# A change to a kernel

A Trainium2 kernel in raw Bass. Each change is traced through the code before it is run; then its result is given, and at the end why.

## The inputs

From the reference program:

~~~python
kernel_name = 'mk_flamingo_gated_d1_seqx_r4_f5b802'
~~~

The reference program's inputs, by name, type and shape:

~~~text
x: float32 [4, 512, 512]
ctx_512: float32 [4, 512, 128]
g_xattn: float32 [1]
g_ffn: float32 [1]
L0_xattn_Wq: float32 [128, 128]
L0_xattn_Wk: float32 [128, 128]
L0_xattn_gamma_raw: float32 []
L0_ffn_gate_w: float32 [8, 512]
L0_ffn_w1: float32 [8, 1024, 512]
L0_ffn_w2: float32 [8, 512, 1024]
L0_ffn_w3: float32 [8, 1024, 512]
~~~

## The kernel

This version passes the check below. Parts that the changes do not touch are left out, as marked.

~~~python
from contextlib import ExitStack
import concourse.bass as bass
from concourse import mybir
F32 = mybir.dt.float32
F32R = mybir.dt.float32r
BF16 = mybir.dt.bfloat16
F16 = mybir.dt.float16
I8 = mybir.dt.int8
I32 = mybir.dt.int32
U32 = mybir.dt.uint32
ALU = mybir.AluOpType
ACT = mybir.ActivationFunctionType
AX = mybir.AxisListType
P = 128
B, N, D = 4, 512, 512
TOKENS = B * N
TB = N // P
TILES = B * TB
HALF = TILES // 2
KTH = int(N * 0.3)
SIM_SCALE = 1.0 / (32.0 ** 0.5 * 4.0)
EPS = 1e-5
E, I = 8, 1024
DC = D // P
IC = I // P
COLS = 512
PAIR = 2 * TB
PICKS = 2 * PAIR
EARLY, WRITTEN = 1, 2
PER = TOKENS // P + EARLY
PLACES = E * PER
REGION = PER * P
META, TOKEN, SCALE, SHIFT = D, D + E, D + E + 1, D + E + 2
ROW = D + E + 3
GROUPS, OPS, OPW = 3, 4, 1024
SEARCH = 4
ON_VECTOR = 3
WINDOW = 8
AIM = KTH - (WINDOW + 1) / 2
NEWTON = 180.5
BIG = 3.0e38
WORK_END = 2064
SCRATCH = TB * N + 2 * N
WARM = 10
MOST_BLOCKS = 2 * TOKENS // P + E + WRITTEN
def build(nc, x, xT, ctxT, wq_rows, wk_rows, gateT, weights, gains, out):
    found = nc.dram_tensor("found", (P + TOKENS, ROW), F32).ap()
# ... lines 48 to 53 left out
    with stack:
        def sb(name, shape, dt=F32, on=stack):
            return on.enter_context(nc.sbuf_tensor(name, shape, dt))
        def sem(name):
            return stack.enter_context(nc.semaphore(name))
        raw = sb("raw", [P, GROUPS, OPS * OPW])
# ... lines 60 to 73 left out
        part1 = ExitStack()
        front = sb("front", [P, TILES * N + 4096 + WORK_END], F32, part1)
        S = front[:, 0:TILES * N].rearrange("p (t n) -> p t n", n=N)
        work = front[:, TILES * N:TILES * N + 4096 + WORK_END]
        xb = sb("xb", [P, B, TB, D], F32, part1)
        scratch = sb("scratch", [P, SCRATCH], F32, part1)
        wq = sb("wq", [P, P], F32, part1)
        wk = sb("wk", [P, P], F32, part1)
        gate_w = sb("gate_w", [P, DC, E], F32, part1)
        gate_c = sb("gate_c", [P, DC, E], F32, part1)
        row_sum = sb("row_sum", [P, TILES], F32, part1)
        minus_mean = sb("minus_mean", [P, B, TB], F32, part1)
        spread = sb("spread", [P, TILES], F32, part1)
        gap = sb("gap", [P, PAIR], F32, part1)
        upper = sb("upper", [P, P], BF16, part1)
        ones_b = sb("ones_b", [P, P], BF16, part1)
        ones_f = sb("ones_f", [P, 1], F32, part1)
        gain_in = sb("gain_in", [P, 3], F32, part1)
        gain = sb("gain", [P, 6], F32, part1)
        tanh_x, gamma, tanh_f, c1, c2, neg_c1 = (gain[:, k:k + 1] for k in range(6))
        small = sb("small", [P, 16], F32, part1)
        sim_mv = sb("sim_mv", [P, TILES, 2], F32, part1)
        sim_sd = sb("sim_sd", [P, TILES], F32, part1)
        half_pow = sb("half_pow", [P, TILES], F32, part1)
        rsqrt_pow = sb("rsqrt_pow", [P, TB], F32, part1)
        low = sb("low", [P, TILES, 2], F32, part1)
# ... lines 100 to 111 left out
        rank8 = sb("rank8", [P, TILES, 8], F32, part1)
        pick = sb("pick", [P, TILES, 8], F32, part1)
        thr = sb("thr", [P, TILES], F32, part1)
        settled = sb("settled", [P, 1], F32, part1)
        settled_i = sb("settled_i", [P, 1], I32, part1)
        max8 = sb("max8", [P, 8], F32, part1)
        ln_stats = sb("ln_stats", [P, TB, 6], F32, part1)
        ln_mv = sb("ln_mv", [P, B, TB, 2], F32, part1)
        ln_v = sb("ln_v", [P, 2, B, TB], F32, part1)
        ln_r = sb("ln_r", [P, 2, B, TB], F32, part1)
        ln_m = sb("ln_m", [P, 2, B, TB], F32, part1)
        ln_s = sb("ln_s", [P, B, TB], F32, part1)
        ln_o = sb("ln_o", [P, 2, B, TB], F32, part1)
        score, place = top8[:, 0:PAIR, :], top8[:, PAIR:2 * PAIR, :]
        best = sb("best", [P, PAIR, 8], F32, part1)
# ... lines 127 to 134 left out
        before = sb("before", [P, 3, E], BF16, part1)
# ... lines 136 to 160 left out
        xtile = sb("xtile", [P, ROW])
        xT_hi = sb("xT_hi", [P, DC, P], F32R)
        xT_lo = sb("xT_lo", [P, DC, P], F32R)
        act_g = sb("act_g", [P, 2, COLS])
        h = sb("h", [P, 2, COLS])
# ... lines 166 to 172 left out
        ctx_sb = work[:, 0:2048].rearrange("p (b n) -> p b n", b=B)
        base_score = wk[:, :].rearrange("p (t e) -> p t e", e=E)
        wqk = scratch[:, 0:P]
        ones = scratch[:, P:2 * P]
        sim_stats = scratch[:, 2 * P:2 * P + 6 * TILES].rearrange("p (b i s) -> p b i s", b=B, s=6)
        pad = scratch[:, 512:512 + ROW]
        xT_in_raw = [raw[:, 1, DC * N * k:DC * N * (k + 1)].rearrange("p (c n) -> p c n", c=DC) for k in range(2)]
        QT = [work[:, 2048 + N * k:2048 + N * (k + 1)] for k in range(2)]
        flags = [work[:, 3072 + 256 * k:3328 + 256 * k].bitcast(BF16) for k in range(ON_VECTOR)]
        signs = [work[:, 3840 + 128 * k:3968 + 128 * k].bitcast(I8) for k in range(2 * (HALF - ON_VECTOR))]
        IN_WORK = (4096 + WORK_END) // N
        masked = [work[:, N * k:N * (k + 1)] for k in range(IN_WORK)]
        masked += [scratch[:, N * k:N * (k + 1)] for k in range(TILES - IN_WORK)]
        below = [raw[:, 2, 128 * k:128 * (k + 1)].bitcast(I8) for k in range(TILES)]
        left_over = masked[TILES - 1]
        A = [work[:, 2048 * k:2048 * (k + 1)].rearrange("p (i n) -> p i n", i=TB) for k in range(2)]
        routing = [scratch, xb[:, 2:4, :, :].rearrange("p b i n -> p (b i n)")]
        SLOTS = PICKS * P // 2
        in_slot = [r[:, 0:SLOTS].bitcast(F16).rearrange("p (m s) -> p m s", s=P) for r in routing]
        in_column = [r[:, SLOTS:SLOTS + PICKS * PLACES // 2].bitcast(F16).rearrange("p (m c) -> p m c", m=PICKS) for r in routing]
# ... lines 193 to 196 left out
        token_i = meta[:, :, :, TOKEN - D].bitcast(I32)
        even = [S[:, TB * k:TB * (k + 1), :] for k in (0, 1, 2, 1)]
        bank = [stack.enter_context(nc.psum_tensor(f"bank{k}", [P, COLS], F32)) for k in range(8)]
        GATE, UP, Y_BANK, X_BANK = (0, 2), (1, 3), 7, 6
        H_BANK = (4, 5)
        X_FIRST = 0
        base_ps = bank[7][:, 256:256 + TILES * E].rearrange("p (t e) -> p t e", e=E)
        gate_ps = bank[6][:, 64:64 + E]
        settled_ps = bank[6][0:1, 64:65]
        scores_ps = [bank[k][:, 128:128 + PAIR * E].rearrange("p (i e) -> p i e", e=E) for k in (7, 5)]
        rank_ps = [bank[k][:, 0:PAIR * E].rearrange("p (i e) -> p i e", e=E) for k in (7, 5)]
        early_ps = bank[7][:, PAIR * E:PAIR * E + 1]
        total_ps = bank[5][:, PAIR * E:PAIR * E + E]
        early_row_ps = bank[7][:, 96:98]
        turned_ps = [bank[k][0:E, :] for k in (4, 6, 4, 6)]
        rows_ps = bank[6][:, 0:PLACES]
        wqk_in, gate_in, gain_in_s = sem("wqk_in"), sem("gate_in"), sem("gain_in_s")
        ctx_in = [sem(f"ctx_in{b}") for b in range(B)]
        x_in = [sem(f"x_in{b}") for b in range(B)]
        xT_in = [sem(f"xT_in{b}") for b in range(B)]
        raw_in = [sem(f"raw_in{q}") for q in range(GROUPS)]
        raw_in_0 = [sem(f"raw_in_0_{q}") for q in range(GROUPS)]
# ... lines 219 to 223 left out
        probe_set = [sem("probe_set0"), sem("probe_set1")]
        act_counted = [sem("act_counted0"), sem("act_counted1")]
        probe_final, masked_set = sem("probe_final"), sem("masked_set")
        top8_set, half_counted, all_counted = sem("top8_set"), sem("half_counted"), sem("all_counted")
        settled_set, settled_mm, thr_set = sem("settled_set"), sem("settled_mm"), sem("thr_set")
        gains_act, gains_set = sem("gains_act"), sem("gains_set")
        ln1_stats, base_set = sem("ln1_stats"), sem("base_set")
        ln1_set, ln2_set, pads_in, blank_in = sem("ln1_set"), sem("ln2_set"), sem("pads_in"), sem("blank_in")
        sig_set, A_set, AA_mm, x1_set = sem("sig_set"), sem("A_set"), sem("AA_mm"), sem("x1_set")
        x1_stored = [sem(f"x1_stored{b}") for b in range(B)]
        x1_found, meta_found = [sem(f"x1_found{b}") for b in range(B)], [sem(f"meta_found{q}") for q in range(2)]
        scores_mm, meta_set = sem("scores_mm"), sem("meta_set")
        turned_mm, turned_out = sem("turned_mm"), sem("turned_out")
        gate_sums, gate_set, base_mm, base_out, even_out = sem("gate_sums"), sem("gate_set"), sem("base_mm"), sem("base_out"), sem("even_out")
        ones_set, mean_set, spread_set = sem("ones_set"), sem("mean_set"), sem("spread_set")
        lead_set, share_set, mask_set, rank_mm = sem("lead_set"), sem("share_set"), sem("mask_set"), sem("rank_mm")
# ... lines 240 to 251 left out
        def entry(eng, row, e, least, most):
            return eng.value_load(table[0:1, bass.ds(e + row * E, 1)], min_val=least, max_val=most)
        def blocks(eng, e):
            first = entry(eng, 0, e, 0, MOST_BLOCKS - 1)
            end = entry(eng, 1, e, 1, MOST_BLOCKS)
            return eng.Fori(first, end)
        block = stack.enter_context(nc.Block())
        @block.sync
        def _(sp):
            sp.dma_start(wq[:, :], wq_rows).then_inc(wqk_in, 16)
            sp.dma_start(wk[:, :], wk_rows).then_inc(wqk_in, 16)
            for b in range(B):
                sp.dma_start(ctx_sb[:, b, :], ctxT[:, b, :]).then_inc(ctx_in[b], 16)
            sp.dma_start(gate_w[:, :, :], gateT).then_inc(gate_in, 16)
            for b in range(B):
                sp.dma_start(xb[:, b, :, :], x_tiles[b]).then_inc(x_in[b], 16)
            def load_xT(b):
                sp.dma_start(xT_in_raw[b % 2], xT[b]).then_inc(xT_in[b], 16)
            load_xT(0)
            load_xT(1)
            sp.dma_start(raw[:, 0, :], w_groups[0, 0]).then_inc(raw_in_0[0], 16)
            sp.wait_ge(consts, 1)
            sp.dma_start(found[P + PAIR * P:P + TOKENS, :].rearrange("(i p) d -> p i d", p=P),
                         pad.unsqueeze(1).to_broadcast([P, PAIR, ROW])).then_inc(blank_in, 16)
            for b in range(2, B):
                sp.wait_ge(base_mm, b - 1)
                load_xT(b)
            sp.wait_ge(base_mm, B)
            sp.dma_start(raw[:, 1, :], w_groups[0, 1]).then_inc(raw_in_0[1], 16)
            sp.wait_ge(all_counted, 1)
            sp.dma_start(raw[:, 2, :], w_groups[0, 2]).then_inc(raw_in_0[2], 16)
            def store_x1(b):
                sp.wait_ge(x1_set, TB * (b + 1))
                if b >= 2:
                    sp.wait_ge(blank_in, 16)
                sp.dma_start(found_x[b], xb[:, b, :, :]).then_inc(x1_found[b], 16)
                sp.dma_start(out_tiles[b], xb[:, b, :, :]).then_inc(x1_stored[b], 16)
            def store_meta(q):
                sp.wait_ge(meta_set, q + 1)
                sp.dma_start(found_meta[q], meta[:, 2 * q:2 * q + 2, :, :].rearrange("p b i n -> p (b i) n")).then_inc(meta_found[q], 16)
            store_x1(0)
            store_x1(1)
            store_meta(0)
            store_x1(2)
            store_x1(3)
            store_meta(1)
            def next_weights(e):
                for q in range(GROUPS):
                    sp.wait_ge(lo_set[q], OPS * e + OPS)
                    sp.dma_start(raw[:, q, :], w_groups[bass.ds(e + 1, 1), q, :, :].squeeze(0)).then_inc(raw_in[q], 16)
            next_weights(0)
            with sp.Fori(1, E - 1) as e:
                next_weights(e)
        @block.gpsimd
        def _(pool):
            nc.gpsimd.memset(half_pow[:, :], 0.5)
            nc.gpsimd.memset(rsqrt_pow[:, :], -0.5)
            nc.gpsimd.memset(ident[:, :], 0.0)
            nc.gpsimd.memset(no_shift[:, :], 0)
            nc.gpsimd.memset(upper[:, :], 1.0)
            nc.gpsimd.memset(ones_b[:, :], 1.0)
            nc.gpsimd.memset(ones_f[:, :], 1.0)
            nc.gpsimd.memset(pad, 0.0)
            nc.gpsimd.memset(before[:, 0, :], 0.0)
            nc.gpsimd.memset(ones, 1.0).then_inc(ones_set, 1)
            nc.gpsimd.iota(rank8[:, :, :], [[0, TILES], [1, 8]], 1, 0, allow_small_or_imprecise_dtypes=True)
            nc.gpsimd.iota(expert_no[:, :], [[1, E]], 0, 0, allow_small_or_imprecise_dtypes=True)
            nc.gpsimd.iota(region_row[:, :, :], [[0, PAIR], [REGION, E]], 0, 0, allow_small_or_imprecise_dtypes=True)
            nc.gpsimd.iota(token_i, [[P, TILES]], 0, 1)
# ... lines 321 to 334 left out
            pool.drain()
            nc.gpsimd.memset(small[:, 0:1], 0.0).then_inc(consts, 1)
            pool.wait_ge(consts, 1)
            pool.dma_start(out[TOKENS:TOKENS + P, :], pad[:, 0:D]).then_inc(y_added, 16)
# ... lines 339 to 345 left out
            steps = [0]
            def then(instruction):
                steps[0] += 1
                instruction.then_inc(pool_step, 1)
                pool.wait_ge(pool_step, steps[0])
            def base_scales(b):
                pool.wait_ge(ln1_stats, b + 1)
                then(nc.gpsimd.tensor_scalar(ln_v[:, 0, b, :], ln_mv[:, b, :, 1], EPS, 1.0, ALU.add, ALU.mult))
                then(nc.gpsimd.tensor_tensor(ln_r[:, 0, b, :], ln_v[:, 0, b, :], rsqrt_pow[:, :], ALU.pow))
                then(nc.gpsimd.tensor_tensor(ln_m[:, 0, b, :], ln_r[:, 0, b, :], ln_mv[:, b, :, 0], ALU.mult))
                nc.gpsimd.tensor_scalar(ln_s[:, b, :], ln_r[:, 0, b, :], c1, 1.0, ALU.mult, ALU.add)
                nc.gpsimd.tensor_scalar(ln_o[:, 0, b, :], ln_m[:, 0, b, :], neg_c1, 1.0, ALU.mult, ALU.mult).then_inc(ln1_set, 1)
            def row_scales(b):
                pool.wait_ge(spread_set, b + 1)
                then(nc.gpsimd.tensor_scalar(ln_v[:, 1, b, :], spread[:, TB * b:TB * (b + 1)], 1.0 / D, EPS, ALU.mult, ALU.add))
                then(nc.gpsimd.tensor_tensor(meta[:, b, :, SCALE - D], ln_v[:, 1, b, :], rsqrt_pow[:, :], ALU.pow))
                nc.gpsimd.tensor_tensor(meta[:, b, :, SHIFT - D], meta[:, b, :, SCALE - D], minus_mean[:, b, :], ALU.mult).then_inc(ln2_set, 1)
            def columns_of(q):
# ... lines 364 to 368 left out
            def gather(at):
                nc.gpsimd.indirect_dma_start(
                    xtile[:, :], None, found, bass.IndirectOffsetOnAxis(ap=at, axis=0),
                    bounds_check=P + TOKENS - 1, oob_is_err=True,
                ).then_inc(xtile_in, 16)
            pool.wait_ge(gains_set, 1)
            for b in range(B):
                base_scales(b)
                pool.drain()
                for i in range(TB):
                    nc.gpsimd.tensor_scalar(xb[:, b, i, :], xb[:, b, i, :], ln_s[:, b, i:i + 1],
                                            ln_o[:, 0, b, i:i + 1], ALU.mult, ALU.add).then_inc(base_set, 1)
            row_scales(0)
            row_scales(1)
# ... lines 383 to 405 left out
            def add_blocks(e):
                with blocks(pool, e) as g:
                    add_y(g)
# ... lines 409 to 425 left out
        def _(pe):
            pe.wait_ge(wqk_in, 32)
            nc.tensor.matmul(bank[7][:, 0:P], wq[:, :], wk[:, :], start=True, stop=True).then_inc(wqk_mm, 1)
            def project(b):
                pe.wait_ge(ctx_in[b], 16)
                nc.tensor.matmul(bank[4 + b % 2][:, :], wqk[:, :], ctx_sb[:, b, :], start=True, stop=True).then_inc(qk_mm, 1)
            pe.wait_ge(wqk_set, 1)
            project(0)
            project(1)
            for b in range(B):
                pe.wait_ge(qk_out, b + 1)
                for i in range(TB):
                    if b > 0:
                        pe.wait_ge(sim_out, TB * (b - 1) + i + 1)
                    nc.tensor.matmul(bank[i][:, :], QT[b % 2][:, i * P:(i + 1) * P], ctx_sb[:, b, :], start=True, stop=True).then_inc(sim_mm, 1)
                if b + 2 < B:
                    project(b + 2)
            pe.wait_ge(gate_in, 16)
            pe.wait_ge(ones_set, 1)
            for c in range(DC):
                last = nc.tensor.matmul(gate_ps, ones, gate_w[:, c, :], start=(c == 0), stop=(c == DC - 1))
            last.then_inc(gate_sums, 1)
            def base_scores(b):
                pe.wait_ge(xT_in[b], 16)
                for i in range(TB):
                    for c in range(DC):
                        last = nc.tensor.matmul(base_ps[:, TB * b + i, :], xT_in_raw[b % 2][:, c, i * P:(i + 1) * P], gate_c[:, c, :],
                                                start=(c == 0), stop=(c == DC - 1))
                last.then_inc(base_mm, 1)
            pe.wait_ge(consts, 1)
            pe.wait_ge(gate_set, 1)
            for b in range(B):
                base_scores(b)
            pe.wait_ge(settled_set, 1)
            nc.tensor.matmul(settled_ps, ones_f[:, :], settled[:, :], start=True, stop=True).then_inc(settled_mm, 1)
            for _ in range(WARM):
                nc.tensor.matmul(bank[5][:, 0:P], ident[:, :], ident[:, :], start=True, stop=True)
            def add_transposed(b, tiles):
                At = A[b % 2]
                pe.wait_ge(A_set, b + 1)
                for i in tiles:
                    if b > 0:
                        pe.wait_ge(even_out, TB * (b - 1) + i + 1)
                    for j in range(TB):
                        nc.tensor.matmul(bank[i][:, j * P:(j + 1) * P], At[:, j, i * P:(i + 1) * P],
                                         ident[:, :], start=(j == 0), stop=False, is_transpose=True)
                    nc.tensor.matmul(bank[i][:, :], ident[:, :], At[:, i, :], start=False, stop=True).then_inc(AA_mm, 1)
            def even_scores(b):
                pe.wait_ge(even_out, TB * (b + 1))
                if b >= 2:
                    pe.wait_ge(turned_out, b - 1)
                for c in range(DC):
                    last = nc.tensor.matmul(turned_ps[b], gate_c[:, c, :], even[b][:, c, :], start=(c == 0), stop=(c == DC - 1))
                last.then_inc(turned_mm, 1)
            def turn_scores(b):
                pe.wait_ge(turned_out, b + 1)
                pe.wait_ge(base_out, 1)
                for i in range(TB):
                    last = nc.tensor.transpose(scores_ps[b // 2][:, b % 2 * TB + i, :], turned[b][:, i * P:(i + 1) * P], ident[0:E, 0:E])
                last.then_inc(scores_mm, 1)
            def ranks(q):
                pe.wait_ge(mask_set, q + 1)
                nc.tensor.matmul(rank_ps[q], upper[:, :], mask[:, :, :], start=True, stop=False)
                for j in range(PAIR - 1):
                    nc.tensor.matmul(rank_ps[q][:, j + 1:, :], ones_b[:, :], mask[:, j:j + 1, :].to_broadcast([P, PAIR - 1 - j, E]),
                                     start=False, stop=False)
                nc.tensor.matmul(rank_ps[q], ones_b[:, :], before[:, q:q + 1, :].to_broadcast([P, PAIR, E]), start=False, stop=True)
                if q == 0:
                    last = nc.tensor.matmul(early_ps, ones_b[:, :], before[:, 1, 0:1], start=True, stop=True)
                else:
                    last = nc.tensor.matmul(total_ps, ones_b[:, :], before[:, 2, :], start=True, stop=True)
                last.then_inc(rank_mm, 1)
# ... lines 498 to 511 left out
            def three(out_ap, hi, lo, hi_w, lo_w, start, stop):
                nc.tensor.matmul(out_ap, hi, hi_w, start=start, stop=False)
                nc.tensor.matmul(out_ap, lo, hi_w, start=False, stop=False)
                return nc.tensor.matmul(out_ap, hi, lo_w, start=False, stop=stop)
            def transpose_x(n, into=X_BANK):
                pe.wait_ge(xn_set, n)
                for c in range(DC):
                    last = nc.tensor.transpose(bank[into][:, c * P:(c + 1) * P], xtile[:, c * P:(c + 1) * P], ident[:, :])
                last.then_inc(xT_mm, 1)
# ... lines 521 to 528 left out
            def transpose_h(s):
                for c in range(DC):
                    last = nc.tensor.transpose(bank[H_BANK[s]][:, c * P:(c + 1) * P], h[:, s, c * P:(c + 1) * P], ident[:, :])
                last.then_inc(hT_mm[s], 1)
# ... lines 533 to 640 left out
        def _(act):
# ... lines 642 to 645 left out
            nc.scalar.activation(gamma, gain_in[:, 1:2], ACT.Sigmoid)
            nc.scalar.activation(tanh_f, gain_in[:, 2:3], ACT.Tanh).then_inc(gains_act, 1)
            act.wait_ge(wqk_mm, 1)
            nc.scalar.activation(wqk[:, :], bank[7][:, 0:P], ACT.Copy).then_inc(wqk_set, 1)
            def projected(b):
                act.wait_ge(qk_mm, b + 1)
                if b >= 2:
                    act.wait_ge(sim_mm, TB * (b - 1))
                nc.scalar.activation(QT[b % 2], bank[4 + b % 2][:, :], ACT.Copy).then_inc(qk_out, 1)
            def similar(b):
                for i in range(TB):
                    act.wait_ge(sim_mm, b * TB + i + 1)
                    nc.scalar.activation(S[:, b * TB + i, :], bank[i][:, :], ACT.Copy).then_inc(sim_out, 1)
# ... lines 659 to 678 left out
            def count_masked(t):
                return nc.scalar.activation(below[t], masked[t], ACT.Sign, bias=small[:, 6:7], scale=1.0,
                                            accum_out=act_sum[:, t:t + 1])
            def split_high(q, steps):
                for j in steps:
                    nc.scalar.activation(w_hi[q][:, j, :], raw[:, q, j * OPW:(j + 1) * OPW], ACT.Copy).then_inc(hi_set[q], 1)
            def sigmoids(b):
                if b >= 2:
                    act.wait_ge(AA_mm, TB * (b - 1))
                act.wait_ge(top8_set, TILES // 2)
                nc.scalar.activation(A[b % 2], S[:, b * TB:(b + 1) * TB, :], ACT.Sigmoid, scale=SIM_SCALE).then_inc(sig_set, 1)
            def even_rows(b, tiles=range(TB)):
                if b == 3:
                    act.wait_ge(turned_mm, 2)
                    act.wait_ge(x1_set, 2 * TB)
                for i in tiles:
                    act.wait_ge(AA_mm, TB * b + i + 1)
                    nc.scalar.activation(even[b][:, i, :], bank[i][:, :], ACT.Copy, scale=c2).then_inc(even_out, 1)
            def spreads(b):
                act.wait_ge(mean_set, b + 1)
                if b % 2 == 1:
                    act.wait_ge(spread_set, b)
                for i in range(TB):
                    t = TB * b + i
                    last = nc.scalar.activation(squares[b // 2][:, i, :], xb[:, b, i, :], ACT.Square, bias=minus_mean[:, b, i:i + 1],
                                                scale=1.0, accum_out=spread[:, t:t + 1])
                last.then_inc(spread_set, 1)
            def shares(q):
                act.wait_ge(lead_set, q + 1)
                nc.scalar.activation(share[:, :, :], lead[:, :, :], ACT.Sigmoid).then_inc(share_set, 1)
            def normal_x(n):
                act.wait_ge(xtile_in, n * 16)
                nc.scalar.activation(xtile[:, 0:D], xtile[:, 0:D], ACT.Identity, bias=xtile[:, SHIFT:SHIFT + 1],
                                     scale=xtile[:, SCALE:SCALE + 1]).then_inc(xn_set, 1)
            def x_high(n, of=X_BANK):
                act.wait_ge(xT_mm, n)
                nc.scalar.activation(xT_hi[:, :, :], bank[of][:, :].rearrange("p (c n) -> p c n", c=DC), ACT.Copy).then_inc(xhi_set, 1)
            act.wait_ge(probe_final, 1)
            for t in range(TILES):
                if t == 3 * TB:
                    act.wait_ge(half_counted, 1)
                    sigmoids(0)
                    sigmoids(1)
                act.wait_ge(masked_set, t + 1)
                last = count_masked(t)
                if t == TILES // 2 - 1:
                    last.then_inc(half_counted, 1)
            last.then_inc(all_counted, 1)
            def turned_scores(b):
                act.wait_ge(turned_mm, b + 1)
                nc.scalar.activation(turned[b], turned_ps[b], ACT.Copy).then_inc(turned_out, 1)
            even_rows(0)
            sigmoids(2)
            even_rows(1)
            sigmoids(3)
            turned_scores(0)
            spreads(0)
# ... lines 736 to 754 left out
            def silu(s, nth):
                act.wait_ge(gate_mm[s], nth)
                nc.scalar.activation(act_g[:, s, :], bank[GATE[s]][:, :], ACT.Silu).then_inc(silu_set[s], 1)
            def h_high(s, nth):
                act.wait_ge(hT_mm[s], nth)
                nc.scalar.activation(hT_hi[:, s, :], bank[H_BANK[s]][:, :], ACT.Copy).then_inc(hhi_set[s], 1)
# ... lines 761 to 769 left out
            def fresh_high(q, j, done):
                act.wait_ge(piece_done[q], done[j])
                split_high(q, [j])
# ... lines 773 to 803 left out
                        x_high(nth + 1)
                        h_high(1, nth)
                    act.nop()
        @block.vector
        def _(dve):
            V = nc.vector
            def row_moments(b, tiles):
                for i in tiles:
                    V.bn_stats(ln_stats[:, i, :], xb[:, b, i, :])
            def aggregate(b):
                dve.drain()
                for i in range(TB):
                    last = V.bn_aggr(ln_mv[:, b, i, :], ln_stats[:, i, :])
                last.then_inc(ln1_stats, 1)
                dve.drain()
            def x_stats(b):
                dve.wait_ge(x_in[b], 16)
                row_moments(b, range(TB))
                aggregate(b)
            def sim_rows(b):
                for i in range(TB):
                    dve.wait_ge(sim_out, TB * b + i + 1)
                    V.bn_stats(sim_stats[:, b, i, :], S[:, TB * b + i, :])
            def sim_spread(half):
                dve.drain()
                for t in range(half * HALF, (half + 1) * HALF):
                    last = V.bn_aggr(sim_mv[:, t, :], sim_stats[:, t // TB, t % TB, :])
                last.then_inc(sim_moments, 1)
            V.memset(low[:, :, 1], 296.6)
            V.memset(high[:, :, 1], 58.9)
            def first_probes(half):
                ts = slice(half * HALF, (half + 1) * HALF)
                dve.wait_ge(sd_set, half + 1)
                V.scalar_tensor_tensor(probe[0][:, ts, 0], sim_sd[:, ts], 0.5, sim_mv[:, ts, 0], ALU.mult, ALU.add).then_inc(probe_set[half], 1)
                V.scalar_tensor_tensor(low[:, ts, 0], sim_sd[:, ts], -0.2, sim_mv[:, ts, 0], ALU.mult, ALU.add)
                V.scalar_tensor_tensor(high[:, ts, 0], sim_sd[:, ts], 1.2, sim_mv[:, ts, 0], ALU.mult, ALU.add)
                V.tensor_scalar(slope[:, ts], sim_sd[:, ts], 1.0 / NEWTON, None, ALU.mult)
                dve.drain()
            def flag(half, k):
                for n in range(ON_VECTOR):
                    t = half * HALF + n
                    V.tensor_scalar(flags[n], S[:, t, :], probe[k % 2][:, t, 0:1], None, ALU.is_ge, ALU.add,
                                    accum_out=probe[k % 2][:, t, 1:2])
            def all_counts(half, k):
                dve.wait_ge(act_counted[half], k + 1)
                at = slice(half * HALF + ON_VECTOR, (half + 1) * HALF)
                V.tensor_scalar(probe[k % 2][:, at, 1], act_sum[:, at], -0.5, N / 2.0, ALU.mult, ALU.add)
                dve.drain()
# ... lines 852 to 861 left out
            def second_probes(half):
                ts = slice(half * HALF, (half + 1) * HALF)
                all_counts(half, 0)
                V.scalar_tensor_tensor(frac[:, :], probe[0][:, ts, 1], -AIM, slope[:, ts], ALU.add, ALU.mult)
                dve.drain()
                V.tensor_tensor(probe[1][:, ts, 0], probe[0][:, ts, 0], frac[:, :], ALU.add).then_inc(probe_set[half], 1)
                tighten(half, 0)
            def next_probes(half, k):
                ts = slice(half * HALF, (half + 1) * HALF)
                all_counts(half, k)
                tighten(half, k)
                V.tensor_tensor(span[:, :, :], low[:, ts, :], high[:, ts, :], ALU.subtract)
                dve.drain()
                V.reciprocal(inv[:, :], span[:, :, 1])
                dve.drain()
                V.scalar_tensor_tensor(frac[:, :], low[:, ts, 1], -AIM, inv[:, :], ALU.add, ALU.mult)
                dve.drain()
                V.scalar_tensor_tensor(frac[:, :], frac[:, :], 0.95, span[:, :, 0], ALU.min, ALU.mult)
                dve.drain()
                V.tensor_tensor(probe[(k + 1) % 2][:, ts, 0], low[:, ts, 0], frac[:, :], ALU.subtract).then_inc(probe_set[half], 1)
                dve.drain()
            dve.wait_ge(gains_act, 1)
            V.tensor_tensor(small[:, 1:2], tanh_x, gamma, ALU.mult)
            dve.drain()
            V.tensor_tensor(c1, tanh_x, small[:, 1:2], ALU.subtract)
            V.tensor_scalar(c2, small[:, 1:2], 0.5, None, ALU.mult)
            dve.drain()
            V.tensor_scalar(neg_c1, c1, -1.0, None, ALU.mult).then_inc(gains_set, 1)
            sim_rows(0)
            sim_rows(1)
            sim_spread(0)
            dve.wait_ge(x_in[0], 16)
            row_moments(0, range(2))
            first_probes(0)
            sim_rows(2)
            flag(0, 0)
            sim_rows(3)
            sim_spread(1)
            row_moments(0, range(2, TB))
            aggregate(0)
            first_probes(1)
            second_probes(0)
            flag(1, 0)
            second_probes(1)
            x_stats(1)
            dve.wait_ge(gate_sums, 1)
            V.scalar_tensor_tensor(gate_c[:, :, :], gate_ps.unsqueeze(1).to_broadcast([P, DC, E]), -1.0 / D,
                                   gate_w[:, :, :], ALU.mult, ALU.add).then_inc(gate_set, 1)
            for k in range(1, SEARCH):
                for half in range(2):
                    flag(half, k)
                    next_probes(half, k)
                    if k == 1:
                        x_stats(2 + half)
            V.tensor_scalar(in_window[:, :], high[:, :, 1], float(KTH - WINDOW), None, ALU.is_ge)
            dve.drain()
            last_probe = probe[SEARCH % 2]
            V.copy_predicated(last_probe[:, :, 0], in_window[:, :], high[:, :, 0])
            dve.drain()
            V.memset(small[:, 6:7], BIG / 4).then_inc(probe_final, 1)
            dve.drain()
            for pair in range(TILES // 4):
                tiles = range(pair * 4, pair * 4 + 4)
                if pair == IN_WORK // 4:
                    dve.wait_ge(y_added, 16)
                    dve.wait_ge(pads_in, 16)
                    dve.wait_ge(blank_in, 16)
                for t in tiles:
                    V.tensor_scalar(masked[t], S[:, t, :], last_probe[:, t, 0:1], -BIG, ALU.is_ge, ALU.mult)
                dve.drain()
                for t in tiles:
                    V.tensor_tensor(masked[t], masked[t], S[:, t, :], ALU.add).then_inc(masked_set, 1)
                dve.drain()
                for t in tiles:
                    V.max(top8[:, t, :], masked[t]).then_inc(top8_set, 1)
            dve.wait_ge(base_mm, B)
            dve.wait_ge(ln1_set, B)
            V.tensor_tensor(base_score[:, :, :], base_ps, ln_s[:, :, :].rearrange("p b i -> p (b i)").unsqueeze(2).to_broadcast([P, TILES, E]),
                            ALU.mult).then_inc(base_out, 1)
            dve.wait_ge(all_counted, 1)
            V.tensor_scalar(count[:, :], act_sum[:, :], 0.5, float(KTH) - N / 2.0, ALU.mult, ALU.add)
            dve.drain()
            V.tensor_tensor(pick[:, :, :], rank8[:, :, :], count[:, :].unsqueeze(2).to_broadcast([P, TILES, 8]), ALU.is_equal)
            dve.drain()
            V.tensor_reduce(settled[:, :], pick[:, :, :], AX.XY, ALU.add).then_inc(settled_set, 1)
# ... lines 947 to 968 left out
            with dve.Else():
                dve.nop()
            V.memset(small[:, 3:4], 0.0).then_inc(thr_set, 1)
            dve.drain()
            def mask_A(b):
                dve.wait_ge(sig_set, b + 1)
                for i in range(TB):
                    t = b * TB + i
                    last = V.scalar_tensor_tensor(A[b % 2][:, i, :], S[:, t, :], thr[:, t:t + 1], A[b % 2][:, i, :],
                                                  ALU.is_ge, ALU.mult)
                last.then_inc(A_set, 1)
            def x1(b):
                for i in range(TB):
                    t = TB * b + i
                    dve.wait_ge(even_out, t + 1)
                    V.scalar_tensor_tensor(xb[:, b, i, :], even[b][:, i, :], 1.0, xb[:, b, i, :],
                                           ALU.mult, ALU.add, accum_out=row_sum[:, t:t + 1]).then_inc(x1_set, 1)
                dve.drain()
                V.tensor_scalar(minus_mean[:, b, :], row_sum[:, TB * b:TB * (b + 1)], -1.0 / D, None, ALU.mult).then_inc(mean_set, 1)
            def split_low(q, done, steps):
                for j in steps:
                    dve.wait_ge(hi_set[q], done * OPS + j + 1)
                    V.tensor_tensor(w_lo[q][:, j, :], raw[:, q, j * OPW:(j + 1) * OPW], w_hi[q][:, j, :].bitcast(F32),
                                    ALU.subtract).then_inc(lo_set[q], 1)
            def first_low(q, steps):
                dve.wait_ge(hi_in[q], 16)
                dve.wait_ge(raw_in_0[q], 16)
                if q == 1:
                    for b in range(2):
                        dve.wait_ge(x1_found[b], 16)
                        dve.wait_ge(x1_stored[b], 16)
                for j in steps:
                    V.tensor_tensor(w_lo[q][:, j, :], raw[:, q, j * OPW:(j + 1) * OPW], w_hi[q][:, j, :].bitcast(F32),
                                    ALU.subtract).then_inc(lo_set[q], 1)
            def choose(q):
                dve.wait_ge(scores_mm, 2 * q + 2)
                V.tensor_tensor(score[:, :, :], scores_ps[q], base_score[:, PAIR * q:PAIR * (q + 1), :], ALU.add)
                dve.drain()
                for i in range(PAIR):
                    V.max(best[:, i, :], score[:, i, :])
                dve.drain()
                for i in range(PAIR):
                    V.max_index(best_at[:, i, :], best[:, i, :], score[:, i, :])
                V.tensor_tensor(gap[:, :], best[:, :, 0], best[:, :, 1], ALU.subtract)
                dve.drain()
                V.tensor_copy(best_f[:, :, :], best_at[:, :, 0:2])
                dve.drain()
                V.tensor_tensor(chosen[:, :, :, :], expert_no[:, :].unsqueeze(1).unsqueeze(1).to_broadcast([P, PAIR, 2, E]), best_f[:, :, :].unsqueeze(3).to_broadcast([P, PAIR, 2, E]), ALU.is_equal)
                dve.drain()
                V.tensor_tensor(mask[:, :, :], chosen[:, :, 0, :], chosen[:, :, 1, :], ALU.add)
                V.tensor_reduce(mask_sum[:, :], chosen[:, :, :, :].rearrange("p i k e -> p e (i k)"), AX.X, ALU.add)
                dve.drain()
                V.tensor_tensor(before[:, q + 1, :], before[:, q, :], mask_sum[:, :], ALU.add).then_inc(mask_set, 1)
            def leads(q):
                dve.wait_ge(ln2_set, 2 * q + 2)
                scale = meta[:, 2 * q:2 * q + 2, :, SCALE - D]
                gaps = gap[:, :].rearrange("p (b i) -> p b i", b=2)
                for k, sign in enumerate((1.0, -1.0)):
                    last = V.scalar_tensor_tensor(lead[:, :, k].rearrange("p (b i) -> p b i", b=2), gaps, sign, scale, ALU.mult, ALU.mult)
                last.then_inc(lead_set, 1)
# ... lines 1029 to 1064 left out
            def early_places():
                V.scalar_tensor_tensor(early_slot[:, :], place[:, :, 0], 1.0, mask[:, :, 0], ALU.add, ALU.mult)
                dve.drain()
# ... lines 1068 to 1122 left out
            def place_columns(experts):
                for e in experts:
                    at = 0 if e == 0 else entry(dve, 0, e, 1, MOST_BLOCKS - 1)
                    V.tensor_copy(rows_at[:, bass.ds(at, PER)], region_rows_at[:, e * PER:(e + 1) * PER])
                    dve.drain()
            def next_rows(n):
                return V.tensor_scalar(rows_now[:, :], zero[:, :], rows_at[:, bass.ds(n, 1)], None, ALU.add)
# ... lines 1130 to 1137 left out
            def take_meta():
                dve.drain()
                V.tensor_copy(meta_now[:, :], meta_next[:, :])
                V.tensor_copy(token_now[:, :], token_next[:, :])
                dve.drain()
            def product(s, nth, ups):
                dve.wait_ge(silu_set[s], nth)
                dve.wait_ge(piece_done[s], ups)
                V.tensor_tensor(h[:, s, :], bank[UP[s]][:, :], act_g[:, s, :], ALU.mult).then_inc(h_set[s], 1)
            def h_low(s, nth):
                dve.wait_ge(hhi_set[s], nth)
                V.tensor_tensor(hT_lo[:, s, :], bank[H_BANK[s]][:, :], hT_hi[:, s, :].bitcast(F32), ALU.subtract).then_inc(hT_set[s], 1)
            def scale_y(e, g, ups):
                dve.wait_ge(piece_done[2], ups)
                dve.wait_ge(y_added, g * 16 + 16)
                V.tensor_scalar(y[:, :], bank[Y_BANK][:, :], meta_now[:, bass.ds(e, 1)], None, ALU.mult).then_inc(y_out, 1)
                V.tensor_copy(token_out[:, :], token_now[:, :]).then_inc(y_set, 1)
            mask_A(0)
            mask_A(1)
            x1(0)
            mask_A(2)
            x1(1)
            mask_A(3)
            first_low(0, range(2))
            choose(0)
            leads(0)
            first_low(0, [2])
            places(0)
            early_places()
            early_slots(0)
# ... lines 1168 to 1176 left out
            take_meta()
            V.memset(small[:, 5:6], 0.0).then_inc(y_out, 1)
            first_low(1, [1])
            pad_early()
# ... lines 1181 to 1243 left out
def kernel(x, ctx_512, g_xattn, g_ffn, L0_xattn_Wq, L0_xattn_Wk, L0_xattn_gamma_raw, L0_ffn_gate_w,
# ... lines 1245 to 1248 left out
    def plain(a):
        return np.ascontiguousarray(np.asarray(a))
# ... lines 1251 to 1264 left out
    aps = [nc.dram_tensor(k, a.shape, mybir.dt.from_np(a.dtype), kind="ExternalInput").ap() for k, a in arrays.items()]
    out = nc.dram_tensor("out", (TOKENS + P, D), F32, kind="ExternalOutput").ap()
# ... lines 1267 to 1270 left out
~~~

## The check

Each version is built for the chip and then run in the instruction-level simulator with its race detector on. The run must end, and the outputs must be finite and agree with the reference within bounds. A version can fail by a data race, a semaphore race, a deadlock, NaN or inf, wrong values, a read of memory that it has not written, or a refusal by the build. The simulator fills memory that was never written with NaN and refuses most reads of bytes that still belong to an earlier tile.

## Change 1, to the kernel above

~~~diff
--- before.py
+++ after.py
@@ -80,7 +80,7 @@
         wq = sb("wq", [P, P], F32, part1)
         wk = sb("wk", [P, P], F32, part1)
         gate_w = sb("gate_w", [P, DC, E], F32, part1)
-        gate_c = sb("gate_c", [P, DC, E], F32, part1)
+        gate_c = sb("gate_c", [P, DC, E + 1], F32, part1)
         row_sum = sb("row_sum", [P, TILES], F32, part1)
         minus_mean = sb("minus_mean", [P, B, TB], F32, part1)
         spread = sb("spread", [P, TILES], F32, part1)
@@ -89,8 +89,8 @@
         ones_b = sb("ones_b", [P, P], BF16, part1)
         ones_f = sb("ones_f", [P, 1], F32, part1)
         gain_in = sb("gain_in", [P, 3], F32, part1)
-        gain = sb("gain", [P, 6], F32, part1)
-        tanh_x, gamma, tanh_f, c1, c2, neg_c1 = (gain[:, k:k + 1] for k in range(6))
+        gain = sb("gain", [P, 5], F32, part1)
+        tanh_x, gamma, tanh_f, c1, c2 = (gain[:, k:k + 1] for k in range(5))
         small = sb("small", [P, 16], F32, part1)
         sim_mv = sb("sim_mv", [P, TILES, 2], F32, part1)
         sim_sd = sb("sim_sd", [P, TILES], F32, part1)
@@ -115,8 +115,8 @@
         settled = sb("settled", [P, 1], F32, part1)
         settled_i = sb("settled_i", [P, 1], I32, part1)
         max8 = sb("max8", [P, 8], F32, part1)
-        ln_stats = sb("ln_stats", [P, TB, 6], F32, part1)
-        ln_mv = sb("ln_mv", [P, B, TB, 2], F32, part1)
+        minus_mean_x = sb("minus_mean_x", [P, TILES], F32, part1)
+        spread_x = sb("spread_x", [P, TILES], F32, part1)
         ln_v = sb("ln_v", [P, 2, B, TB], F32, part1)
         ln_r = sb("ln_r", [P, 2, B, TB], F32, part1)
         ln_m = sb("ln_m", [P, 2, B, TB], F32, part1)
@@ -176,13 +176,14 @@
         ones = scratch[:, P:2 * P]
         sim_stats = scratch[:, 2 * P:2 * P + 6 * TILES].rearrange("p (b i s) -> p b i s", b=B, s=6)
         pad = scratch[:, 512:512 + ROW]
-        xT_in_raw = [raw[:, 1, DC * N * k:DC * N * (k + 1)].rearrange("p (c n) -> p c n", c=DC) for k in range(2)]
+        xT_in_raw = [raw[:, 1 + k // 2, DC * N * (k % 2):DC * N * (k % 2 + 1)].rearrange("p (c n) -> p c n", c=DC) for k in range(B)]
         QT = [work[:, 2048 + N * k:2048 + N * (k + 1)] for k in range(2)]
         flags = [work[:, 3072 + 256 * k:3328 + 256 * k].bitcast(BF16) for k in range(ON_VECTOR)]
         signs = [work[:, 3840 + 128 * k:3968 + 128 * k].bitcast(I8) for k in range(2 * (HALF - ON_VECTOR))]
         IN_WORK = (4096 + WORK_END) // N
         masked = [work[:, N * k:N * (k + 1)] for k in range(IN_WORK)]
         masked += [scratch[:, N * k:N * (k + 1)] for k in range(TILES - IN_WORK)]
+        squares_x = raw[:, 2, TILES * P:TILES * P + TB * N].rearrange("p (i n) -> p i n", n=N)
         below = [raw[:, 2, 128 * k:128 * (k + 1)].bitcast(I8) for k in range(TILES)]
         left_over = masked[TILES - 1]
         A = [work[:, 2048 * k:2048 * (k + 1)].rearrange("p (i n) -> p i n", i=TB) for k in range(2)]
@@ -200,7 +201,7 @@
         GATE, UP, Y_BANK, X_BANK = (0, 2), (1, 3), 7, 6
         H_BANK = (4, 5)
         X_FIRST = 0
-        base_ps = bank[7][:, 256:256 + TILES * E].rearrange("p (t e) -> p t e", e=E)
+        base_ps = bank[7][:, 256:256 + TILES * (E + 1)].rearrange("p (t e) -> p t e", e=E + 1)
         gate_ps = bank[6][:, 64:64 + E]
         settled_ps = bank[6][0:1, 64:65]
         scores_ps = [bank[k][:, 128:128 + PAIR * E].rearrange("p (i e) -> p i e", e=E) for k in (7, 5)]
@@ -227,7 +228,7 @@
         top8_set, half_counted, all_counted = sem("top8_set"), sem("half_counted"), sem("all_counted")
         settled_set, settled_mm, thr_set = sem("settled_set"), sem("settled_mm"), sem("thr_set")
         gains_act, gains_set = sem("gains_act"), sem("gains_set")
-        ln1_stats, base_set = sem("ln1_stats"), sem("base_set")
+        mean_x_set, spread_x_set, base_set = sem("mean_x_set"), sem("spread_x_set"), sem("base_set")
         ln1_set, ln2_set, pads_in, blank_in = sem("ln1_set"), sem("ln2_set"), sem("pads_in"), sem("blank_in")
         sig_set, A_set, AA_mm, x1_set = sem("sig_set"), sem("A_set"), sem("AA_mm"), sem("x1_set")
         x1_stored = [sem(f"x1_stored{b}") for b in range(B)]
@@ -264,21 +265,17 @@
                 sp.dma_start(ctx_sb[:, b, :], ctxT[:, b, :]).then_inc(ctx_in[b], 16)
             sp.dma_start(gate_w[:, :, :], gateT).then_inc(gate_in, 16)
             for b in range(B):
+                sp.dma_start(xT_in_raw[b], xT[b]).then_inc(xT_in[b], 16)
+            for b in range(B):
                 sp.dma_start(xb[:, b, :, :], x_tiles[b]).then_inc(x_in[b], 16)
-            def load_xT(b):
-                sp.dma_start(xT_in_raw[b % 2], xT[b]).then_inc(xT_in[b], 16)
-            load_xT(0)
-            load_xT(1)
             sp.dma_start(raw[:, 0, :], w_groups[0, 0]).then_inc(raw_in_0[0], 16)
             sp.wait_ge(consts, 1)
             sp.dma_start(found[P + PAIR * P:P + TOKENS, :].rearrange("(i p) d -> p i d", p=P),
                          pad.unsqueeze(1).to_broadcast([P, PAIR, ROW])).then_inc(blank_in, 16)
-            for b in range(2, B):
-                sp.wait_ge(base_mm, b - 1)
-                load_xT(b)
             sp.wait_ge(base_mm, B)
             sp.dma_start(raw[:, 1, :], w_groups[0, 1]).then_inc(raw_in_0[1], 16)
             sp.wait_ge(all_counted, 1)
+            sp.wait_ge(spread_x_set, B)
             sp.dma_start(raw[:, 2, :], w_groups[0, 2]).then_inc(raw_in_0[2], 16)
             def store_x1(b):
                 sp.wait_ge(x1_set, TB * (b + 1))
@@ -311,6 +308,7 @@
             nc.gpsimd.memset(upper[:, :], 1.0)
             nc.gpsimd.memset(ones_b[:, :], 1.0)
             nc.gpsimd.memset(ones_f[:, :], 1.0)
+            nc.gpsimd.memset(gate_c[:, :, E], 1.0)
             nc.gpsimd.memset(pad, 0.0)
             nc.gpsimd.memset(before[:, 0, :], 0.0)
             nc.gpsimd.memset(ones, 1.0).then_inc(ones_set, 1)
@@ -349,12 +347,12 @@
                 instruction.then_inc(pool_step, 1)
                 pool.wait_ge(pool_step, steps[0])
             def base_scales(b):
-                pool.wait_ge(ln1_stats, b + 1)
-                then(nc.gpsimd.tensor_scalar(ln_v[:, 0, b, :], ln_mv[:, b, :, 1], EPS, 1.0, ALU.add, ALU.mult))
+                pool.wait_ge(spread_x_set, b + 1)
+                then(nc.gpsimd.tensor_scalar(ln_v[:, 0, b, :], spread_x[:, TB * b:TB * (b + 1)], 1.0 / D, EPS, ALU.mult, ALU.add))
                 then(nc.gpsimd.tensor_tensor(ln_r[:, 0, b, :], ln_v[:, 0, b, :], rsqrt_pow[:, :], ALU.pow))
-                then(nc.gpsimd.tensor_tensor(ln_m[:, 0, b, :], ln_r[:, 0, b, :], ln_mv[:, b, :, 0], ALU.mult))
+                then(nc.gpsimd.tensor_tensor(ln_m[:, 0, b, :], ln_r[:, 0, b, :], minus_mean_x[:, TB * b:TB * (b + 1)], ALU.mult))
                 nc.gpsimd.tensor_scalar(ln_s[:, b, :], ln_r[:, 0, b, :], c1, 1.0, ALU.mult, ALU.add)
-                nc.gpsimd.tensor_scalar(ln_o[:, 0, b, :], ln_m[:, 0, b, :], neg_c1, 1.0, ALU.mult, ALU.mult).then_inc(ln1_set, 1)
+                nc.gpsimd.tensor_scalar(ln_o[:, 0, b, :], ln_m[:, 0, b, :], c1, 1.0, ALU.mult, ALU.mult).then_inc(ln1_set, 1)
             def row_scales(b):
                 pool.wait_ge(spread_set, b + 1)
                 then(nc.gpsimd.tensor_scalar(ln_v[:, 1, b, :], spread[:, TB * b:TB * (b + 1)], 1.0 / D, EPS, ALU.mult, ALU.add))
@@ -449,7 +447,7 @@
                 pe.wait_ge(xT_in[b], 16)
                 for i in range(TB):
                     for c in range(DC):
-                        last = nc.tensor.matmul(base_ps[:, TB * b + i, :], xT_in_raw[b % 2][:, c, i * P:(i + 1) * P], gate_c[:, c, :],
+                        last = nc.tensor.matmul(base_ps[:, TB * b + i, :], xT_in_raw[b][:, c, i * P:(i + 1) * P], gate_c[:, c, :],
                                                 start=(c == 0), stop=(c == DC - 1))
                 last.then_inc(base_mm, 1)
             pe.wait_ge(consts, 1)
@@ -475,7 +473,7 @@
                 if b >= 2:
                     pe.wait_ge(turned_out, b - 1)
                 for c in range(DC):
-                    last = nc.tensor.matmul(turned_ps[b], gate_c[:, c, :], even[b][:, c, :], start=(c == 0), stop=(c == DC - 1))
+                    last = nc.tensor.matmul(turned_ps[b], gate_c[:, c, 0:E], even[b][:, c, :], start=(c == 0), stop=(c == DC - 1))
                 last.then_inc(turned_mm, 1)
             def turn_scores(b):
                 pe.wait_ge(turned_out, b + 1)
@@ -713,17 +711,31 @@
             def x_high(n, of=X_BANK):
                 act.wait_ge(xT_mm, n)
                 nc.scalar.activation(xT_hi[:, :, :], bank[of][:, :].rearrange("p (c n) -> p c n", c=DC), ACT.Copy).then_inc(xhi_set, 1)
+            def spreads_x(b):
+                act.wait_ge(x_in[b], 16)
+                if b > 0:
+                    act.wait_ge(spread_x_set, b)
+                for i in range(TB):
+                    t = TB * b + i
+                    last = nc.scalar.activation(squares_x[:, i, :], xb[:, b, i, :], ACT.Square, bias=minus_mean_x[:, t:t + 1],
+                                                scale=1.0, accum_out=spread_x[:, t:t + 1])
+                last.then_inc(spread_x_set, 1)
+            act.wait_ge(mean_x_set, 1)
+            spreads_x(0)
             act.wait_ge(probe_final, 1)
             for t in range(TILES):
+                if t == TB or t == 2 * TB:
+                    spreads_x(t // TB)
                 if t == 3 * TB:
                     act.wait_ge(half_counted, 1)
                     sigmoids(0)
-                    sigmoids(1)
                 act.wait_ge(masked_set, t + 1)
                 last = count_masked(t)
                 if t == TILES // 2 - 1:
                     last.then_inc(half_counted, 1)
             last.then_inc(all_counted, 1)
+            sigmoids(1)
+            spreads_x(3)
             def turned_scores(b):
                 act.wait_ge(turned_mm, b + 1)
                 nc.scalar.activation(turned[b], turned_ps[b], ACT.Copy).then_inc(turned_out, 1)
@@ -807,19 +819,6 @@
         @block.vector
         def _(dve):
             V = nc.vector
-            def row_moments(b, tiles):
-                for i in tiles:
-                    V.bn_stats(ln_stats[:, i, :], xb[:, b, i, :])
-            def aggregate(b):
-                dve.drain()
-                for i in range(TB):
-                    last = V.bn_aggr(ln_mv[:, b, i, :], ln_stats[:, i, :])
-                last.then_inc(ln1_stats, 1)
-                dve.drain()
-            def x_stats(b):
-                dve.wait_ge(x_in[b], 16)
-                row_moments(b, range(TB))
-                aggregate(b)
             def sim_rows(b):
                 for i in range(TB):
                     dve.wait_ge(sim_out, TB * b + i + 1)
@@ -884,35 +883,29 @@
             V.tensor_tensor(small[:, 1:2], tanh_x, gamma, ALU.mult)
             dve.drain()
             V.tensor_tensor(c1, tanh_x, small[:, 1:2], ALU.subtract)
-            V.tensor_scalar(c2, small[:, 1:2], 0.5, None, ALU.mult)
+            V.tensor_scalar(c2, small[:, 1:2], 0.5, None, ALU.mult).then_inc(gains_set, 1)
             dve.drain()
-            V.tensor_scalar(neg_c1, c1, -1.0, None, ALU.mult).then_inc(gains_set, 1)
             sim_rows(0)
             sim_rows(1)
             sim_spread(0)
-            dve.wait_ge(x_in[0], 16)
-            row_moments(0, range(2))
             first_probes(0)
             sim_rows(2)
             flag(0, 0)
             sim_rows(3)
             sim_spread(1)
-            row_moments(0, range(2, TB))
-            aggregate(0)
             first_probes(1)
+            dve.wait_ge(gate_sums, 1)
+            V.scalar_tensor_tensor(gate_c[:, :, 0:E], gate_ps.unsqueeze(1).to_broadcast([P, DC, E]), -1.0 / D,
+                                   gate_w[:, :, :], ALU.mult, ALU.add).then_inc(gate_set, 1)
             second_probes(0)
             flag(1, 0)
             second_probes(1)
-            x_stats(1)
-            dve.wait_ge(gate_sums, 1)
-            V.scalar_tensor_tensor(gate_c[:, :, :], gate_ps.unsqueeze(1).to_broadcast([P, DC, E]), -1.0 / D,
-                                   gate_w[:, :, :], ALU.mult, ALU.add).then_inc(gate_set, 1)
             for k in range(1, SEARCH):
                 for half in range(2):
                     flag(half, k)
                     next_probes(half, k)
-                    if k == 1:
-                        x_stats(2 + half)
+            dve.wait_ge(base_mm, B)
+            V.tensor_scalar(minus_mean_x[:, :], base_ps[:, :, E], -1.0 / D, None, ALU.mult).then_inc(mean_x_set, 1)
             V.tensor_scalar(in_window[:, :], high[:, :, 1], float(KTH - WINDOW), None, ALU.is_ge)
             dve.drain()
             last_probe = probe[SEARCH % 2]
@@ -934,10 +927,6 @@
                 dve.drain()
                 for t in tiles:
                     V.max(top8[:, t, :], masked[t]).then_inc(top8_set, 1)
-            dve.wait_ge(base_mm, B)
-            dve.wait_ge(ln1_set, B)
-            V.tensor_tensor(base_score[:, :, :], base_ps, ln_s[:, :, :].rearrange("p b i -> p (b i)").unsqueeze(2).to_broadcast([P, TILES, E]),
-                            ALU.mult).then_inc(base_out, 1)
             dve.wait_ge(all_counted, 1)
             V.tensor_scalar(count[:, :], act_sum[:, :], 0.5, float(KTH) - N / 2.0, ALU.mult, ALU.add)
             dve.drain()
@@ -977,6 +966,10 @@
                     last = V.scalar_tensor_tensor(A[b % 2][:, i, :], S[:, t, :], thr[:, t:t + 1], A[b % 2][:, i, :],
                                                   ALU.is_ge, ALU.mult)
                 last.then_inc(A_set, 1)
+            def base_scores():
+                dve.wait_ge(ln1_set, B)
+                V.tensor_tensor(base_score[:, :, :], base_ps[:, :, 0:E], ln_s[:, :, :].rearrange("p b i -> p (b i)").unsqueeze(2).to_broadcast([P, TILES, E]),
+                                ALU.mult).then_inc(base_out, 1)
             def x1(b):
                 for i in range(TB):
                     t = TB * b + i
@@ -1158,6 +1151,7 @@
             mask_A(2)
             x1(1)
             mask_A(3)
+            base_scores()
             first_low(0, range(2))
             choose(0)
             leads(0)
~~~

### Trace

1. Hunks in order.
- `gate_c` becomes [P, 4, 9]. `gain` shrinks to 5 columns, without `neg_c1`.
- `ln_stats` and `ln_mv` go. `minus_mean_x` and `spread_x`, each [P, 16], arrive.
- `xT_in_raw` becomes four views over raw groups 1 and 2. `squares_x` is raw group 2, columns 2048..4095.
- `base_ps` becomes 16 x 9 columns of bank 7.
- `ln1_stats` is replaced by `mean_x_set` and `spread_x_set`.
- SP loads all four xT at once, ahead of x, and waits for `spread_x_set` before raw group 2.
- Pool sets the ones column and takes its statistics from the new buffers.
- PE uses `xT_in_raw[b]` and `gate_c[:, c, 0:E]`.
- ACT gains `spreads_x` and moves `sigmoids(1)`.
- DVE loses the bn work on x, computes `gate_c` earlier, computes `minus_mean_x`, and moves the base score after `mask_A(3)`.

2. Space and shapes. Per partition, `gate_c` grows 16 bytes, `gain` loses 4, and 96 + 128 bytes of statistics become 64 + 64. The total does not grow. `base_ps` covers columns 256..399 of 512. `scores_ps[0]` covers 128..191 and `early_ps` column 64, so no overlap arises. Each base matmul has 128 stationary columns and 9 moving columns, within one bank.

3. Do the four xT views fit? DC * N = 2048. For k=0: group 1, 0..2047. For k=1: group 1, 2048..4095. k=2 and k=3 do the same in group 2, which has 4096 columns. `below` takes 16 x 128 = 2048 columns of group 2, and `squares_x` takes 2048..4095, so those two are disjoint. Both lie over xT 2 and 3. The first `squares_x` write follows `act.wait_ge(mean_x_set, 1)`, and DVE raises that after `dve.wait_ge(base_mm, B)`. `below` is written after `probe_final`, later still on DVE. PE has therefore finished reading, which closes it.

4. Is raw overwritten too early by weights? Group 1 waits `base_mm` >= 4, after the last read of xT 0 and 1. Group 2 waits `all_counted` and `spread_x_set` >= 4, so `below` and `squares_x` are finished. Closed by `sp.wait_ge(spread_x_set, B)`.

5. Who writes all nine columns of `gate_c`? Pool writes column 8 before `pool.drain()` and the `consts` increment. DVE writes 0:8 and raises `gate_set`. PE waits for both before `base_scores(0)`. The later `even_scores` reads only 0:8, giving 8 output partitions for `turned_ps`. The ninth product is the sum of x over D, and `-1.0 / D` makes it minus the mean. Each start flag clears written-bits over bank 7, but earlier groups are complete and nothing adds to them again.

6. Arithmetic of the scales. Square with bias minus mean, accumulated over 512 elements, times 1/D plus EPS, is the old variance plus EPS. `ln_m` is r times minus mean, and times `c1` it equals the old r * mean * `neg_c1`. The sign agrees. `spread_x` and `minus_mean_x` are both written before Pool reads them: `spread_x_set` comes from ACT, which itself waited `mean_x_set`.

7. Does `gains_set` on the `c2` instruction cover `c1`? It follows `c1` on DVE. The Trainium skill's PSUM page calls the VectorE queue strict FIFO. The increment fires on completion of the later instruction, so `c1` has completed. The warning on its VectorE page concerns a dependent same-engine read; `c2` reads `small[:, 1:2]`, behind a drain.

8. Do removed blocks take away needed drains? `second_probes(0)` writes `probe[1]` for half 0. `flag(0, 1)` reads it after the drain of `all_counts(1, 0)`. For half 1, the drains of `next_probes(0, 1)` stand between. `frac` is rewritten after an `all_counts` drain. `next_probes` ends with a drain, so `in_window` reads settled `high`. `first_probes` reads `sim_mv` after `sd_set`; its producer is left out. The body of `tighten` is left out, but `all_counts` drains before each next call.

9. Is there a cycle around `mean_x_set`? DVE needs `base_mm` 4, which PE reaches after xT loads, `consts` and `gate_set`. `gate_set` needs `gate_sums`, reached after the similarity loop whose outputs ACT has drained by `sim_rows(3)`. ACT blocks on `mean_x_set` only after its probe counting, which DVE needed earlier; the counting calls are left out, and must stand ahead of the old `probe_final` wait. No cycle.

10. ACT trips. `spreads_x(0)` leaves the semaphore at 1. At t=4, batch 1 waits for 1 and leaves 2. At t=8 batch 2 leaves 3. At t=12, `sigmoids(0)` runs, with `half_counted` already 1. After t=15 come `sigmoids(1)` (`top8_set` >= 8) and `spreads_x(3)`, leaving 4. A[1] overlays masked 4..7, all counted by then. `squares_x` reuse is closed by `act.wait_ge(spread_x_set, b)`.

11. Could Pool overwrite xb in place before ACT squares it? `base_scales(b)` waits `spread_x_set` >= b + 1, and only then are those four tiles scaled. Later batches are separate slices, so no race.

12. Does the delayed base score deadlock or collide in bank 7? `ln1_set` 4 needs `spread_x_set` 4, which needs neither `base_out` nor anything after `mask_A(3)`. PE can complete the additions and `even_scores` for batches 0 and 1 before it needs `base_out`. DVE reaches `base_scores()` after `x1(1)` and `mask_A(3)`, which wait on `even_out` and `sig_set`. PE's call order is in left-out lines; those shown put the `base_out` wait only in `turn_scores`. If `turn_scores(0)` stood ahead of `add_transposed(1)` there, the order would matter; this cannot be settled here. The writes into bank 7 stay behind the read. `choose(0)` reads `base_score` after `scores_mm`, which follows `base_out`.

13. What orders Pool's scaled xb before `x1(0)`? The old DVE wait `ln1_set` >= 4 is now after `x1(1)`. It never covered the four scalings of batch 3, so the earlier version needs a `base_set` wait elsewhere. No printed line waits on `base_set`, so that wait can only be in left-out lines. Whether it stands ahead of `x1(0)` cannot be read. This stays as the main residual risk.

14. Weighing. Buffers, banks, counts and arithmetic close. The riskiest new accesses are the `squares_x` and `below` writes over xT 2 and 3, closed by `dve.wait_ge(base_mm, B)` before `mean_x_set`. The unseen `base_set` wait and PE call order leave possible faults, a race first and a deadlock second, but nothing printed establishes either. The forecast is a pass.

Verdict before the run: it passes the check (chance of passing: 73 in 100).

### Result

The version failed with a data race.

~~~text
RaceCondition: Single-core race (core 0)
READ(xb) without proper synchronization with prior op WRITE(xb) which is Pool instruction #44, but this READ is only synchronized with Pool instructions through #36.
Prior Instruction I-183 :  PL TensorScalarPtr out=[dt.float32@xb_set:[[8192, 128], [1, 512]]] in=[dt.float32@xb_set:[[8192, 128], [1, 512]], dt.float32@ln_s_set:[[16, 128], [1, 1]], dt.float32@ln_o_set:[[32, 128], [1, 1]]] op0=AluOpType.mult reverse0=False op1=AluOpType.add reverse1=False apply_transpose=False is_tensor_scalar_addr=False is_scalar_tensor_tensor=False is_tensor_tensor_scan=False negate_second_output=False  update:S[base_set]++1
Current Instruction I-1910 : DVE TensorScalarPtr wait:S[even_out]>=1 out=[dt.float32@xb_set:[[8192, 128], [1, 512]], dt.float32@row_sum_set:[[16, 128], [1, 1]]] in=[dt.float32@front_set:[[14352, 128], [1, 512]], 1, dt.float32@xb_set:[[8192, 128], [1, 512]]] op0=AluOpType.mult reverse0=False op1=AluOpType.add reverse1=False apply_transpose=False is_tensor_scalar_addr=False is_scalar_tensor_tensor=True is_tensor_tensor_scan=False negate_second_output=False  update:S[x1_set]++1
~~~

## Trying a fix

Step 13 names this gap: I-1910, waiting only `even_out` >= 1 in `x1(0)`, reads xb behind Pool #44 (I-183, incrementing `base_set`), yet is ordered through #36 alone. Moving `ln1_set` caused it. `x1` needs `base_set` >= t + 1 per tile; this covers `x1(1)` too.

~~~diff
--- before.py
+++ after.py
@@ -975,4 +975,5 @@
                     t = TB * b + i
                     dve.wait_ge(even_out, t + 1)
+                    dve.wait_ge(base_set, t + 1)
                     V.scalar_tensor_tensor(xb[:, b, i, :], even[b][:, i, :], 1.0, xb[:, b, i, :],
                                            ALU.mult, ALU.add, accum_out=row_sum[:, t:t + 1]).then_inc(x1_set, 1)
~~~

Pool raises `base_set` once per tile in order, 16 in all, so count t + 1 covers exactly the tile that `x1` reads. Its scalings need `gains_set` and `spread_x_set`, and ACT finishes `spreads_x(3)` before `even_rows(0)`, so the wait closes no cycle. No space is added. The remaining risk is a second ordering that the old `ln1_set` wait supplied to left-out lines, which the first race would have hidden. Chance of passing: 85 in 100.

The patched version passed the check.

The run confirms that the added `base_set` wait cures the fault; it shows no second one, and the patched version was not run on a chip. The move of the base score stays. The wait gives up only the freedom to read an unscaled tile. The printed calls reach `leads(0)` without `x1(2)` or `x1(3)`, so for those batches the new wait is already met behind the `ln2_set` wait there. The printed code shows no other place to mend.

## Why change 1 failed

An engine's read that must see another engine's write needs a wait on a semaphore that follows that write. The rule comes from the message; the Trainium skill's overview likewise says that engines run in parallel unless a semaphore orders them.

Before the change, `ln1_set` at 4 followed the scalings of batches 0 to 2 on Pool's queue, and the `ln2_set` wait in `leads(0)` covered batch 3. With DVE's `ln1_set` wait moved behind `x1(1)`, no wait orders the scalings of batches 0 and 1 ahead of `x1`. A chip could add to an unscaled tile or lose the sum; this was not run.

The trace in hindsight. Step 13 reached the right place and left it as the main residual risk, but misjudged it, and step 14 then forecast a pass. Step 13 reasoned that the earlier version "needs a `base_set` wait elsewhere" because `ln1_set` 4 does not cover batch 3. The printed lines do not bear that inference out.

The printed calls run `x1(0)`, `mask_A(2)`, `x1(1)`, `mask_A(3)`, `first_low(0, range(2))`, `choose(0)`, `leads(0)`, in the version before the change. Batches 2 and 3 are therefore not taken until after `leads(0)`, which has `dve.wait_ge(ln2_set, 2 * q + 2)`. Pool raises `ln2_set` in `row_scales(0)` and `row_scales(1)`, after all sixteen scalings. That version needed no `base_set` wait, so there was no ground for assuming an unseen one.

Step 11 paired Pool's write only with ACT's read of `xb`, not with DVE's `x1`. Step 12 treated the moved wait only as a deadlock and bank question. The deadlock it left open did not appear in the patched version, which keeps the PE order. The printed ACT order already spoke against it: `sigmoids(3)`, which follows `even_rows(1)`, stands before `turned_scores(0)`, so `turn_scores(0)` could not stand ahead of `add_transposed(1)` in a kernel that ends.

To carry over. When a wait moves later on an engine's queue, list every access it now follows instead of precedes, and for each that conflicts with another engine's access the old wait ordered (a write on either side, or in PSUM any two accesses to one bank and quadrant, reads included), name a remaining ordering that covers it. A gap in what the old wait covered should be traced to a printed later wait, such as `ln2_set` here, before an unseen one is assumed.
